# A change to a kernel

A Trainium2 kernel in raw Bass. Each change is traced through the code before it is run; then its result is given, and at the end why.

## The inputs

From the reference program:

~~~python
kernel_name = 'mk_seq_preln_d1_jaxref_r8_30298d'
_drawn_inputs = setup_inputs
def setup_inputs(seed: int=0):
    np.random.seed(seed)
    _w = jnp.asarray
    def _L0_attn_setup():
        import jax, jax.numpy as jnp
        import numpy as np
        D_MODEL = 128
        N_HEADS = 16
        D_HEAD = D_MODEL // N_HEADS
        B, L = (2, 256)
        key = jax.random.key(seed)
        ks = jax.random.split(key, 9)
        s = 1.0 / np.sqrt(D_MODEL)
        inp = {'x': jax.random.normal(ks[0], (B, L, D_MODEL), dtype=jnp.float32)}
        for i, name in enumerate(['wq', 'wk', 'wv', 'wo']):
            inp[name + '_w'] = jax.random.normal(ks[1 + 2 * i], (D_MODEL, D_MODEL), dtype=jnp.float32) * s
            inp[name + '_b'] = jax.random.normal(ks[2 + 2 * i], (D_MODEL,), dtype=jnp.float32) * 0.01
        return inp
    _L0_attn_in = _L0_attn_setup()
    def _L0_ffn_setup():
        import jax, jax.numpy as jnp
        import numpy as np
        NUM_EXPERTS = 8
        TOP_K = 2
        key = jax.random.key(seed)
        ks = jax.random.split(key, 6)
        B, S, D, H, E = (4, 128, 128, 256, NUM_EXPERTS)
        x = jax.random.normal(ks[0], (B, S, D), dtype=jnp.float32)
        Wg = jax.random.normal(ks[1], (D, E), dtype=jnp.float32) * 0.02
        W1 = jax.random.normal(ks[2], (E, D, H), dtype=jnp.float32) * 0.02
        b1 = jax.random.normal(ks[3], (E, H), dtype=jnp.float32) * 0.02
        W2 = jax.random.normal(ks[4], (E, H, D), dtype=jnp.float32) * 0.02
        b2 = jax.random.normal(ks[5], (E, D), dtype=jnp.float32) * 0.02
        return {'x': x, 'Wg': Wg, 'W1': W1, 'b1': b1, 'W2': W2, 'b2': b2}
    _L0_ffn_in = _L0_ffn_setup()
    _d = {'L0_attn_x': _L0_attn_in['x'], 'L0_attn_wq_w': _L0_attn_in['wq_w'], 'L0_attn_wq_b': _L0_attn_in['wq_b'], 'L0_attn_wk_w': _L0_attn_in['wk_w'], 'L0_attn_wk_b': _L0_attn_in['wk_b'], 'L0_attn_wv_w': _L0_attn_in['wv_w'], 'L0_attn_wv_b': _L0_attn_in['wv_b'], 'L0_attn_wo_w': _L0_attn_in['wo_w'], 'L0_attn_wo_b': _L0_attn_in['wo_b'], 'L0_ffn_Wg': _L0_ffn_in['Wg'], 'L0_ffn_W1': _L0_ffn_in['W1'], 'L0_ffn_b1': _L0_ffn_in['b1'], 'L0_ffn_W2': _L0_ffn_in['W2'], 'L0_ffn_b2': _L0_ffn_in['b2']}
    _x0 = _d['L0_attn_x']
    _d['L0_attn_x'] = jax.random.normal(jax.random.fold_in(jax.random.key(seed), 1), (8, 512, 128), dtype=_x0.dtype)
    del _x0
    return _d
def setup_inputs(seed=0):
    import zlib
    import numpy as np
    out = dict(_drawn_inputs(seed))
    spreads = {}
    factors = {'L0_attn_wq_b': 5.877,
     'L0_attn_wk_b': 8.0,
     'L0_attn_wv_b': 8.0,
     'L0_attn_wo_b': 200.0,
     'L0_ffn_Wg': 21.42,
     'L0_ffn_W1': 24.238,
     'L0_ffn_b1': 178.831,
     'L0_ffn_W2': 8.0,
     'L0_ffn_b2': 200.0}
    for name, (base, spread) in spreads.items():
        noise = np.random.default_rng([zlib.crc32(name.encode()), seed]).standard_normal(out[name].shape)
        drawn = base * np.exp(spread * noise) if base else spread * noise
        out[name] = jnp.asarray(drawn.astype(out[name].dtype))
    for name, factor in factors.items():
        out[name] = (out[name] * factor).astype(out[name].dtype)
    return out
~~~

## The kernel

This version passes the check below. Parts that the changes do not touch are left out, as marked.

~~~python
from contextlib import ExitStack
import concourse.bass as bass
from concourse import mybir
ALU = mybir.AluOpType
ACT = mybir.ActivationFunctionType
AX_X = mybir.AxisListType.X
F32 = mybir.dt.float32
BF16 = mybir.dt.bfloat16
I32 = mybir.dt.int32
U32 = mybir.dt.uint32
P = 128
HEADS = 16
DH = P // HEADS
EPS = 1e-5
def wait(eng, sem, value, most=None):
    if isinstance(value, int):
        value = value if most is None else min(value, most)
        if value <= 0:
            return
    eng.wait_ge(sem, value)
def tile_slots(stages, n_tiles):
    lags = [lag for lag, _ in stages]
    for s in range(min(lags), n_tiles + max(lags)):
        for lag, stage in stages:
            if 0 <= s - lag < n_tiles:
                stage(s - lag)
def preln_linear_attention_moe(nc, x, w_qkv, b_qkv, w_o, b_o, w_gate, w1, b1, w2, b2, out):
    B, L, D = x.shape
    E, _, H = w1.shape
    T = L // P
    N = B * T
    TOKENS = N * P
    HC = H // P
    OUTER = D * DH
    K = 2
    ROW = D + 2
    REGION = TOKENS + P
    PAD_BLOCK = E * REGION
    NOWHERE = K * TOKENS
    G = 16
    W = 4
    READ = 8
    STATE_AFTER = 7
    BLOCKS = (K * TOKENS + E * (P - 1)) // P
    EARLY = 5
    FIRST = (K * EARLY * L - E * (P - 1)) // P
    FIRST -= FIRST % READ
    REST = BLOCKS - FIRST
    STEPS = 2
    RING = 4
    OUTER_RING = 4
    QKV_RING = 3 * T
    AHEAD = [range(0, T), range(T, 2 * T), range(2 * T, N)]
    assert D == P and T == 4 and H == HC * P
    with ExitStack() as ctx:
        def sb(name, shape, dt=F32):
            return ctx.enter_context(nc.sbuf_tensor(name, shape, dt))
        def sem(name):
            return ctx.enter_context(nc.semaphore(name))
        dispatched = nc.dram_tensor("dispatched", [PAD_BLOCK + P, ROW], F32, kind="Internal").ap()
        returned = nc.dram_tensor("returned", [K * TOKENS, D], F32, kind="Internal").ap()
        ident = sb("ident", [P, P])
        causal = sb("causal", [P, P])
        earlier = sb("earlier", [P, P], BF16)
        ones = sb("ones", [P, P], BF16)
        headmask = sb("headmask", [P, P])
        expert_no = sb("expert_no", [P, E])
        region_of = sb("region_of", [1, E])
        region_h = sb("region_h", [P, E], BF16)
        block_no = sb("block_no", [1, BLOCKS])
        block_row = sb("block_row", [1, BLOCKS])
        padding = sb("padding", [P, ROW])
        wqkv_sb = sb("wqkv_sb", [P, 3 * D])
        bias_bc = sb("bias_bc", [P, 4 * D])
        bias_high = sb("bias_high", [P, 4 * D], BF16)
        bias_rest = sb("bias_rest", [P, 4 * D])
        bias_middle = sb("bias_middle", [P, 4 * D], BF16)
        bias_parts = sb("bias_parts", [P, 4 * D], BF16)
        wo_sb = sb("wo_sb", [P, D])
        wg_sb = sb("wg_sb", [P, E])
        w1_sb = sb("w1_sb", [P, E * H])
        b1_col = sb("b1_col", [P, E * HC])
        w2_sb = sb("w2_sb", [P, HC, E * D])
        b2_bc = sb("b2_bc", [P, E * D])
        b2_high = sb("b2_high", [P, E * D], BF16)
        b2_middle = sb("b2_middle", [P, E * D], BF16)
        b2_parts = sb("b2_parts", [P, E * D], BF16)
        x_sb = sb("x_sb", [P, N * D])
        eps = sb("eps", [P, 1])
        first_log = sb("first_log", [P, 1])
        log1 = sb("log1", [P, N])
        log2 = sb("log2", [P, N])
        stats = sb("stats", [P, N, 6])
        mv = sb("mv", [P, N, 2])
        norm = sb("norm", [P, N, 2])
        back = sb("back", [P, N * K * D])
        xn = sb("xn", [P, RING, D])
        xnT = sb("xnT", [P, RING, P])
        qT = sb("qT", [P, T, P])
        qkv = sb("qkv", [P, QKV_RING, 3 * D])
        outer = back[:, 0:OUTER_RING * OUTER].rearrange("p (r f) -> p r f", r=OUTER_RING)
# ... lines 102 to 148 left out
        ps = ctx.enter_context(nc.psum_tensor("ps", [P, 8, 512], F32))
# ... lines 150 to 174 left out
        prod_done, o_done, oT_mm, oT_done = sem("prod_done"), sem("o_done"), sem("oT_mm"), sem("oT_done")
        att_mm, x2_done = sem("att_mm"), sem("x2_done")
        mean2_done, spread2_done, log2_done, rstd2_done, norm2_done = (
            sem("mean2_done"), sem("spread2_done"), sem("log2_done"), sem("rstd2_done"), sem("norm2_done"))
# ... lines 179 to 194 left out
        def tile(g):
            return x_sb[:, g * P:(g + 1) * P]
        def states(g):
            return (T - 1) * (g // T) + g % T if g >= 0 else 0
        def returns(t):
            return (BLOCKS - t - 1) // G + 1
        def batches(g):
            return (g + 1) // T if g >= 0 else 0
        def heads(ap):
            return ap.rearrange("p (h a) -> p h a", h=HEADS)
        def bcast(ap):
            return ap.partition_broadcast(P)
# ... lines 207 to 209 left out
        N_FILLS = 6
        N_CONSTS = 8
        block = ctx.enter_context(nc.Block())
        def apart(eng):
            eng.sem_inc(passed, 1)
        def read(engine, numbers, most):
            return nc.values_load_multi_w_load_instructions(
                numbers, engines=[engine], min_val=0, max_val=most,
                skip_runtime_bounds_check_because="the table's steps bound them")[1]
        def block_step(stages, k):
            for lag, stage in stages:
                if 0 <= k - lag < BLOCKS:
                    stage(k - lag)
        def numbers(table, n):
            part, at = (0, n) if n < FIRST else (1, n - FIRST)
            last = min(at + READ, (FIRST, REST)[part])
            return part, table[part][0:1, at:last]
        @block.sync
        def _(sp):
            def load_x(b):
                return sp.dma_start(x_sb[:, b * T * D:(b + 1) * T * D].rearrange("p (t d) -> p t d", t=T), x_t[b])
# ... lines 231 to 247 left out
            def load_block(n):
# ... lines 249 to 256 left out
                if n == 0:
                    sp.wait_ge(dispatch_first, 16 * K * T * EARLY)
                if n == FIRST:
                    sp.wait_ge(pads_done, 16 * (E + 1))
                    sp.wait_ge(dispatch_rest, 16 * K * (N - T * EARLY))
                wait(sp, return_done[n % G], 16 * (n // G))
                sp.dma_start(xt[:, n % G, :], dispatched[bass.ds(row_of[n], P), :]).then_inc(xt_in[n % G], 16)
# ... lines 264 to 272 left out
        def _(pool):
# ... lines 274 to 295 left out
            def outer_product(g):
                if g % 2:
                    return
                wait(pool, qkv_done, g + 1)
                wait(pool, run_done, g + 1 - OUTER_RING)
                k = heads(qkv[:, g % QKV_RING, D:2 * D]).unsqueeze(2).to_broadcast([P, HEADS, DH, DH])
                v = heads(qkv[:, g % QKV_RING, 2 * D:3 * D]).unsqueeze(3).to_broadcast([P, HEADS, DH, DH])
                pool.tensor_tensor(outer[:, g % OUTER_RING, :].rearrange("p (h b a) -> p h b a", h=HEADS, b=DH), k, v,
                                   ALU.mult).then_inc(outer_pool, 1)
                if g == 0:
                    pool.iota(padding[:, D:ROW].bitcast(I32), pattern=[[0, ROW - D]], base=NOWHERE, channel_multiplier=0).then_inc(consts, 1)
                    pool.iota(block_no[:, :], pattern=[[1, BLOCKS]], base=0, channel_multiplier=0,
                              allow_small_or_imprecise_dtypes=True).then_inc(consts, 1)
                    pool.iota(block_row[:, :], pattern=[[P, BLOCKS]], base=0, channel_multiplier=0,
                              allow_small_or_imprecise_dtypes=True).then_inc(consts, 1)
                    pool.memset(one_row[:, :], 1.0).then_inc(consts, 1)
            def dispatch(g):
                wait(pool, slot_done, batches(g - g % T + T - 1))
                wait(pool, rows_done, g + 1)
                wait(pool, chosen_done, g + 1)
                apart(pool)
                for k in range(K):
                    pool.indirect_dma_start(
                        out=dispatched[:, :], out_offset=bass.IndirectOffsetOnAxis(ap=slot[:, g * K + k:g * K + k + 1], axis=0),
                        in_=rows[:, g, k, :], in_offset=None).then_inc(dispatch_first if g < T * EARLY else dispatch_rest, 16)
            def b2_split(g):
                if g == 3:
                    pool.wait_ge(b2_in, 16)
                    pool.memset(b2_parts[:, :], 0.0).then_inc(b2_step, 1)
                    pool.tensor_copy(b2_high[:, :], b2_bc[:, :]).then_inc(b2_step, 1)
                elif g == 5:
                    pool.wait_ge(b2_step, 2)
                    pool.tensor_tensor(b2_bc[:, :], b2_bc[:, :], b2_high[:, :], ALU.subtract).then_inc(b2_step, 1)
                elif g == 7:
                    pool.wait_ge(b2_step, 3)
                    pool.tensor_copy(b2_middle[:, :], b2_bc[:, :]).then_inc(b2_step, 1)
                elif g == 9:
                    pool.wait_ge(b2_step, 4)
                    pool.wait_ge(outer_pool, 5)
                    pool.tensor_copy(b2_parts[0:1, :], b2_high[0:1, :]).then_inc(b2_done, 1)
                    pool.wait_ge(b2_done, 1)
                    pool.tensor_copy(b2_parts[32:33, :], b2_middle[32:33, :]).then_inc(b2_done, 1)
                    pool.wait_ge(b2_done, 2)
                    pool.tensor_tensor(b2_parts[64:65, :], b2_bc[64:65, :], b2_middle[64:65, :], ALU.subtract).then_inc(b2_done, 1)
                    pool.wait_ge(b2_done, 3)
            def send_back(n):
                wait(pool, y_done, n + 1)
                apart(pool)
                pool.indirect_dma_start(
                    out=returned[:, :], out_offset=bass.IndirectOffsetOnAxis(ap=xt[:, n % G, D:D + 1].bitcast(I32), axis=0),
                    in_=y_sb[:, n % G, :], in_offset=None,
                    bounds_check=K * TOKENS - 1, oob_is_err=False).then_inc(return_done[n % G], 16)
            sent = 0
            for s in range(N + 16):
                if s >= 16:
                    dispatch(s - 16)
                if s < N:
                    outer_product(s)
                    b2_split(s)
                more = 2 if s == T * (EARLY + 1) + 15 else 1 if s >= T * (EARLY + 1) + 16 else 0
                for _ in range(more):
                    send_back(sent)
                    sent += 1
            for n in range(sent, BLOCKS):
                send_back(n)
        @block.scalar
        def _(act):
            act.wait_ge(bias_step, 1)
            for part in range(3):
                act.dma_start(bias_bc[32 * part:32 * part + 1, 0:3 * D], b_qkv.rearrange("(one n) -> one n", one=1)).then_inc(bias_in, 16)
                act.dma_start(bias_bc[32 * part:32 * part + 1, 3 * D:4 * D], b_o.rearrange("(one n) -> one n", one=1)).then_inc(bias_in, 16)
            act.wait_ge(eps_done, 1)
            act.preload_act_table_set("natural_log_exp_and_others")
            act.activation(first_log[:, :], eps[:, :], ACT.Ln).then_inc(first_done, 1)
            def deviation1(n):
                own = AHEAD[n]
                act.wait_ge(stats_done, own.stop)
                act.activation(log1[:, own.start:own.stop], mv[:, own.start:own.stop, 1], ACT.Ln, bias=eps[:, 0:1]).then_inc(log1_done, 1)
                act.wait_ge(log1_done, n + 1)
                act.activation(norm[:, own.start:own.stop, 0], log1[:, own.start:own.stop], ACT.Exp, scale=-0.5).then_inc(rstd_done, 1)
            def deviations_ahead(g):
                if g == 0 or g == 3:
                    deviation1(1 if g == 0 else 2)
            def mean2_out(g):
                wait(act, x2_done, g + 1)
                act.activation(unread[:, 0, :], tile(g), ACT.Identity, scale=-1.0 / D,
                               accum_out=mean2[:, g:g + 1]).then_inc(mean2_done, 1)
            def spread2_out(g):
                wait(act, mean2_done, g + 1)
                act.activation(unread[:, 1, :], tile(g), ACT.Square, bias=mean2[:, g:g + 1],
                               accum_out=spread2[:, g:g + 1]).then_inc(spread2_done, 1)
            def variance_log2(g):
                wait(act, spread2_done, g + 1)
                act.activation(log2[:, g:g + 1], spread2[:, g:g + 1], ACT.Ln, bias=eps[:, 0:1], scale=1.0 / D).then_inc(log2_done, 1)
            def scale2_out(g):
                wait(act, log2_done, g + 1)
                act.activation(norm2[:, g, 0:1], log2[:, g:g + 1], ACT.Exp, scale=-0.5).then_inc(rstd2_done, 1)
            def shift2_out(g):
                wait(act, rstd2_done, g + 1)
                act.activation(norm2[:, g, 1:2], mean2[:, g:g + 1], ACT.Identity, scale=norm2[:, g, 0:1]).then_inc(norm2_done, 1)
            def chosen(g):
                if g % T < T - 1:
                    return
                b = g // T
                wait(act, ids_done, 1)
                wait(act, grec_done, b + 1)
                for u in range(T):
                    act.activation(rows[:, g + 1 - T + u, :, D + 1], top[:, u, 0:K], ACT.Identity,
                                   scale=grec[:, u:u + 1]).then_inc(chosen_done, 1)
            def normalize(g):
                wait(act, norm_done, 1 + (g >= AHEAD[1].start) + (g >= AHEAD[2].start))
                wait(act, T1_done, g + 1 - RING)
                act.activation(xn[:, g % RING, :], tile(g), ACT.Identity, bias=norm[:, g, 1:2],
                               scale=norm[:, g, 0:1]).then_inc(xn_done, 1)
            def xnT_out(g):
                wait(act, T1_done, g + 1)
                wait(act, qkv_mm, g + 1 - RING)
                act.activation(xnT[:, g % RING, :], ps_T1, ACT.Identity).then_inc(xnT_done, 1)
            def qkv_out(g):
                old = g - QKV_RING
                wait(act, qkv_mm, g + 1)
                wait(act, outer_pool, old // 2 + 1)
                wait(act, outer_dve, (old + 1) // 2)
                wait(act, prod_done, old + 1)
                wait(act, kv_done, states(old - old % T + T - 1))
                act.activation(qkv[:, g % QKV_RING, :], ps_qkv, ACT.Identity).then_inc(qkv_done, 1)
            def exponentials(g):
                if g % T < T - 1:
                    return
                wait(act, shift_done, batches(g))
                wait(act, topi_done, g + 1 - T)
                wait(act, gsum_done, batches(g) - 1)
                act.activation(expd[:, :, :], shifted[:, :, :], ACT.Exp).then_inc(exp_done, 1)
            def rows_out(g):
                wait(act, norm2_done, g + 1)
                wait(act, x2_done, g + 1)
                act.activation(rows[:, g, :, 0:D], tile(g).unsqueeze(1).to_broadcast([P, K, D]), ACT.Identity,
                               bias=norm2[:, g, 1:2], scale=norm2[:, g, 0:1]).then_inc(rows_done, 1)
            def qT_out(g):
                if g % T == 0:
                    return
                wait(act, qT_mm, states(g))
                wait(act, oT_mm, g + 1 - T)
                act.activation(qT[:, g % T, :], ps_qT, ACT.Identity).then_inc(qT_done, 1)
            def oT_out(g):
                wait(act, oT_mm, g + 1)
                wait(act, att_mm, g + 1 - RING)
                act.activation(oT[:, g % RING, :], ps_oT, ACT.Identity).then_inc(oT_done, 1)
            def xn2T_out(g):
                wait(act, T2_done, g + 1)
                wait(act, lg_mm, g + 1 - RING)
                act.activation(xn2T[:, g % RING, :], ps_T2, ACT.Identity).then_inc(xn2T_done, 1)
            bias_at = {}
            def bias_registers(n):
                if n % READ == 0:
                    part, at = numbers(b1_at, n)
                    act.wait_ge(table_done[part], 3)
                    bias_at.update(enumerate(read(mybir.EngineType.Activation, at, (E - 1) * HC), n))
            def xT_out(n):
                wait(act, TX_done, n + 1)
                wait(act, h_mm, n + 1 - W)
                act.activation(xT[:, n % W, :], ps_x, ACT.Identity).then_inc(xT_done, 1)
            def hT_out(n):
                wait(act, h_mm, n + 1)
                wait(act, y_mm, n + 1 - W)
                if n == 0:
                    act.wait_ge(w_ffn, (2 + HC) * 16)
                for c in range(HC):
                    act.activation(hT[:, n % W, c, :], ps_h[n % 2][:, c * P:(c + 1) * P], ACT.Relu,
                                   bias=b1_col[:, bass.ds(bias_at[n] + c, 1)]).then_inc(hT_done, 1)
            block_stages = [(1, xT_out), (3, hT_out), (-3, bias_registers)]
            tile_stages = [(10, mean2_out), (12, exponentials), (10, spread2_out), (0, qkv_out), (10, variance_log2), (11, xn2T_out), (10, scale2_out),
                           (-1, xnT_out), (10, shift2_out), (6, qT_out), (10, rows_out), (-2, normalize), (7, oT_out), (13, chosen),
                           (-2, deviations_ahead)]
            deviation1(0)
            k = -3
            for s in range(-2, N + 13):
                for lag, stage in tile_stages:
                    if 0 <= s - lag < N:
                        stage(s - lag)
                if s >= N + 4:
                    for _ in range(STEPS):
                        block_step(block_stages, k)
                        k += 1
            for k in range(k, BLOCKS + 3):
                block_step(block_stages, k)
            for b in range(B):
                act.wait_ge(both_added, b + 1)
                act.dma_start(out_t[b], x_sb[:, b * T * D:(b + 1) * T * D].rearrange("p (t d) -> p t d", t=T)).then_inc(stored, 16)
        @block.vector
        def _(dve):
            dve.memset(bias_bc[:, :], 0.0).then_inc(bias_step, 1)
            dve.memset(eps[:, :], EPS).then_inc(eps_done, 1)
            dve.memset(ident[:, :], 0.0).then_inc(fills, 1)
            dve.memset(causal[:, :], 1.0).then_inc(fills, 1)
            dve.memset(headmask[:, :], 1.0).then_inc(fills, 1)
            dve.memset(earlier[:, :], 1.0).then_inc(fills, 1)
            dve.memset(region_h[:, :], 0.0).then_inc(fills, 1)
            dve.memset(padding[:, :], 0.0).then_inc(fills, 1)
            dve.memset(ones[:, :], 1.0).then_inc(bias_done, 1)
            dve.memset(bias_parts[:, :], 0.0).then_inc(bias_step, 1)
            dve.memset(picked[:, 0, T, :], 0.0).then_inc(before_done, 1)
            def mean1_out(b):
                own = range(b * T, (b + 1) * T)
                dve.wait_ge(x_in[b], 16)
                for g in own:
                    dve.bn_stats(stats[:, g, :], tile(g)).then_inc(stats_raw, 1)
                for g in own:
                    dve.wait_ge(stats_raw, g + 1)
                    dve.bn_aggr(mv[:, g, :], stats[:, g, :]).then_inc(stats_done, 1)
            def scale1_out(n):
                own = AHEAD[n]
                dve.wait_ge(rstd_done, n + 1)
                dve.scalar_tensor_tensor(out=norm[:, own.start:own.stop, 1], in0=mv[:, own.start:own.stop, 0], scalar=-1.0,
                                         in1=norm[:, own.start:own.stop, 0], op0=ALU.mult, op1=ALU.mult).then_inc(norm_done, 1)
            def scales_ahead(g):
                if g == 0:
                    scale1_out(2)
            def add_residual(g):
                wait(dve, att_mm, g + 1)
                dve.tensor_tensor(tile(g), ps_att, tile(g), ALU.add).then_inc(x2_done, 1)
            def outer_product(g):
                if g % 2 == 0:
                    return
                wait(dve, qkv_done, g + 1)
                wait(dve, run_done, g + 1 - OUTER_RING)
                k = heads(qkv[:, g % QKV_RING, D:2 * D]).unsqueeze(2).to_broadcast([P, HEADS, DH, DH])
                v = heads(qkv[:, g % QKV_RING, 2 * D:3 * D]).unsqueeze(3).to_broadcast([P, HEADS, DH, DH])
                dve.tensor_tensor(outer[:, g % OUTER_RING, :].rearrange("p (h b a) -> p h b a", h=HEADS, b=DH), k, v,
                                  ALU.mult).then_inc(outer_dve, 1)
            def attend(g):
                wait(dve, run_done, g + 1)
                wait(dve, qkv_done, g + 1)
                wait(dve, o_done, g - 1)
                q = heads(qkv[:, g % QKV_RING, 0:D]).unsqueeze(2).to_broadcast([P, HEADS, DH, DH])
                run = ps_run[g % 2].rearrange("p u f -> p (u f)").rearrange("p (h b a) -> p h b a", h=HEADS, b=DH)
                dve.tensor_tensor(prod[:, g % 2, :].rearrange("p (h b a) -> p h b a", h=HEADS, b=DH), run, q,
                                  ALU.mult).then_inc(prod_done, 1)
            def state_out(g):
                if g % T == 0:
                    return
                wait(dve, kv_done, states(g))
                wait(dve, oT_mm, g + 1 - T)
                dve.tensor_tensor(state[:, g % T, :], ps_state, headmask[:, :], ALU.mult).then_inc(state_done, 1)
            def attend_sum(g):
                wait(dve, prod_done, g + 1)
                wait(dve, oT_mm, g + 1 - RING)
                dve.tensor_reduce(o_sb[:, g % RING, :], prod[:, g % 2, :].rearrange("p (f a) -> p f a", a=DH),
                                  AX_X, ALU.add).then_inc(o_done, 1)
            def over_e(ap):
                return ap[:, :].unsqueeze(2).to_broadcast([P, T, E])
            def softmax_start(g):
                if g % T < T - 1:
                    return
                wait(dve, lg_mm, g + 1)
                dve.tensor_reduce(gmax[:, :], ps_lg, AX_X, ALU.max).then_inc(gmax_done, 1)
                wait(dve, gmax_done, batches(g))
                dve.tensor_tensor(shifted[:, :, :], ps_lg, over_e(gmax), ALU.subtract).then_inc(shift_done, 1)
            def softmax_end(g):
# ... lines 555 to 575 left out
                wait(dve, pick_done, b + 1)
                with nc.allow_low_precision("zero or one is exact in bfloat16"):
                    dve.tensor_reduce(picked[:, b, 0:T, :], pick[:, :, :, :].rearrange("p t k e -> p t e k"),
                                      AX_X, ALU.add).then_inc(picked_done, 1)
# ... lines 580 to 584 left out
            def places(g):
                if g % T < T - 1:
                    return
                b = g // T
                wait(dve, place_mm, b + 1)
                dve.tensor_tensor(place_of[:, :, :, :], pick[:, :, :, :], ps_place.unsqueeze(2).to_broadcast([P, T, K, E]),
                                  ALU.mult).then_inc(placeof_done, 1)
                wait(dve, placeof_done, b + 1)
                with nc.allow_low_precision("a single term of each sum is not zero"):
                    dve.tensor_reduce(slot[:, b * T * K:(b + 1) * T * K].rearrange("p (t k) -> p t k", t=T), place_of[:, :, :, :],
                                      AX_X, ALU.add).then_inc(slot_done, 1)
# ... lines 596 to 615 left out
            def step(ins):
                nonlocal steps
                steps += 1
                ins.then_inc(table_step, 1)
                dve.wait_ge(table_step, steps)
            def experts_of(i):
                dve.tensor_scalar(w1_at[i][:, :], expert_f[i][:, :], float(E - 1), float(H), ALU.min, ALU.mult).then_inc(table_done[i], 1)
                dve.tensor_scalar(b1_at[i][:, :], expert_f[i][:, :], float(E - 1), float(HC), ALU.min, ALU.mult).then_inc(table_done[i], 1)
                dve.tensor_scalar(w2_at[i][:, :], expert_f[i][:, :], float(E - 1), float(D), ALU.min, ALU.mult).then_inc(table_done[i], 1)
            def blocks_of(i, m, ends):
                step(dve.tensor_tensor(past[i][:, :, :], block_no[:, 0:m].unsqueeze(2).to_broadcast([1, m, E]),
                                       ends[:, :].unsqueeze(1).to_broadcast([1, m, E]), ALU.is_ge))
                step(dve.tensor_reduce(expert_f[i][:, :], past[i][:, :, :], AX_X, ALU.add))
                experts_of(i)
                step(dve.tensor_tensor(skipped[i][:, :, :], past[i][:, :, :], jump[i][:, :].unsqueeze(1).to_broadcast([1, m, E]),
                                       ALU.mult))
                step(dve.tensor_reduce(row_f[i][:, :], skipped[i][:, :, :], AX_X, ALU.add))
            def count_first():
                dve.wait_ge(cnt_mm, 1)
                dve.tensor_copy(cnt_i[:, :], ps_cnt).then_inc(cnt_read, 1)
            def first_table():
                dve.wait_ge(consts, N_CONSTS)
                dve.wait_ge(cnt_read, 1)
                step(dve.tensor_scalar(cnt_i[:, :], cnt_i[:, :], P.bit_length() - 1, None, ALU.arith_shift_right))
                step(dve.tensor_copy(n_full[:, :], cnt_i[:, :]))
                step(dve.tensor_tensor_scan(end_full[:, :], one_row[:, :], n_full[:, :], 0.0, ALU.mult, ALU.add))
                step(dve.tensor_scalar(jump[0][:, :], n_full[:, :], -float(P), float(REGION), ALU.mult, ALU.add))
                blocks_of(0, FIRST, end_full)
                step(dve.tensor_tensor(row_f[0][:, :], row_f[0][:, :], block_row[:, 0:FIRST], ALU.add))
                dve.tensor_scalar(row_at[0][:, :], row_f[0][:, :], float(PAD_BLOCK), None, ALU.min).then_inc(table_done[0], 1)
            def left_by_first():
                step(dve.memset(end_first[:, 0:1], 0.0))
                step(dve.memset(in_first[:, E:E + 1], 0.0))
                step(dve.tensor_scalar(end_first[:, 1:E + 1], end_full[:, :], float(FIRST), None, ALU.min))
                step(dve.tensor_tensor(in_first[:, 0:E], end_first[:, 1:E + 1], end_first[:, 0:E], ALU.subtract))
                step(dve.tensor_tensor(ahead[:, :], in_first[:, 1:E + 1], in_first[:, 0:E], ALU.subtract))
                step(dve.tensor_scalar(ahead[:, :], ahead[:, :], float(P), float(REGION), ALU.mult, ALU.add))
                step(dve.tensor_scalar(first_base[:, :], in_first[:, 0:1], float(P), None, ALU.mult))
            def rest_table():
                dve.wait_ge(cnt_mm, 2)
                dve.tensor_tensor(end_row[:, :], ps_cnt, region_of[0:1, :], ALU.add).then_inc(end_row_done, 1)
                step(dve.tensor_scalar(cnt_i[:, :], ps_cnt, float(P - 1), None, ALU.add))
                step(dve.tensor_scalar(cnt_i[:, :], cnt_i[:, :], P.bit_length() - 1, None, ALU.arith_shift_right))
                step(dve.tensor_copy(n_blocks[:, :], cnt_i[:, :]))
                step(dve.tensor_tensor(n_rest[:, :], n_blocks[:, :], in_first[:, 0:E], ALU.subtract))
                step(dve.tensor_tensor_scan(end_rest[:, :], one_row[:, :], n_rest[:, :], 0.0, ALU.mult, ALU.add))
                step(dve.scalar_tensor_tensor(out=jump[1][:, :], in0=n_rest[:, :], scalar=-float(P), in1=ahead[:, :],
                                              op0=ALU.mult, op1=ALU.add))
                blocks_of(1, REST, end_rest)
                step(dve.scalar_tensor_tensor(out=row_f[1][:, :], in0=row_f[1][:, :], scalar=first_base[:, 0:1], in1=block_row[:, 0:REST],
                                              op0=ALU.add, op1=ALU.add))
                dve.tensor_scalar(row_at[1][:, :], row_f[1][:, :], float(PAD_BLOCK), None, ALU.min).then_inc(table_done[1], 1)
            w1_from = {}
            def registers(n):
                if n % READ == 0:
                    part, at = numbers(w1_at, n)
                    dve.wait_ge(table_done[part], 3)
                    w1_from.update(enumerate(read(mybir.EngineType.DVE, at, (E - 1) * H), n))
            def w1_out(n):
                if n == 0:
                    dve.wait_ge(w_ffn, (2 + HC) * 16)
                wait(dve, h_mm, n + 1 - W)
                dve.tensor_copy(w1_of[:, n % W, :], w1_sb[:, bass.ds(w1_from[n], H)]).then_inc(w1_done, 1)
            def y_weighted(n):
                wait(dve, y_mm, n + 1)
                wait(dve, return_done[n % G], 16 * (n // G))
                dve.tensor_scalar(y_sb[:, n % G, :], ps_y, xt[:, n % G, D + 1:D + 2], None, ALU.mult).then_inc(y_done, 1)
            block_stages = [(5, y_weighted), (0, w1_out), (-3, registers)]
            tile_stages = [(5, add_residual), (9, softmax_end), (1, attend_sum), (8, softmax_start), (0, attend), (0, scales_ahead),
                           (9, places), (2, state_out), (-2, outer_product)]
            k = -3
            for s in range(-2, N + 9):
                for lag, stage in tile_stages:
                    if 0 <= s - lag < N:
                        stage(s - lag)
                    if s == N and stage is add_residual:
                        count_first()
                if s == N:
                    first_table()
                elif s == N + 3:
                    left_by_first()
                if s > N:
                    for _ in range(STEPS):
                        block_step(block_stages, k)
                        k += 1
            for _ in range(2 * STEPS):
                block_step(block_stages, k)
                k += 1
            rest_table()
            for k in range(k, BLOCKS + 5):
                block_step(block_stages, k)
            for b in range(B):
                x2_b = x_sb[:, b * T * D:(b + 1) * T * D].rearrange("p (t d) -> p t d", t=T)
                y_b = back[:, b * T * K * D:(b + 1) * T * K * D].rearrange("p (t k d) -> p t k d", t=T, k=K)
                dve.wait_ge(back_in[b], 16)
                dve.tensor_tensor(x2_b, x2_b, y_b[:, :, 0, :], ALU.add).then_inc(first_added, 1)
                dve.wait_ge(first_added, b + 1)
                dve.tensor_tensor(x2_b, x2_b, y_b[:, :, 1, :], ALU.add).then_inc(both_added, 1)
        @block.tensor
        def _(pe):
            def transpose1(g):
                wait(pe, xn_done, g + 1)
                wait(pe, xnT_done, g)
                wait(pe, oT_done, g - 8)
                pe.transpose(ps_T1, xn[:, g % RING, :], ident[:, :]).then_inc(T1_done, 1)
            def project(g):
                wait(pe, xnT_done, g + 1)
                wait(pe, qkv_done, g)
                wait(pe, shift_done, batches(g - 12))
                pe.matmul(ps_qkv, xnT[:, g % RING, :], wqkv_sb[:, :], start=True, stop=False)
                wait(pe, bias_done, 4)
                pe.matmul(ps_qkv, ones[:, :], bias_parts[:, 0:3 * D], start=False, stop=True).then_inc(qkv_mm, 1)
            def q_transposed(g):
                if g % T == 0:
                    return
                wait(pe, qkv_done, g + 1)
                wait(pe, xnT_done, g + 7, N)
                wait(pe, qT_done, states(g) - 1)
                wait(pe, xn2T_done, g - 5)
                pe.transpose(ps_qT, qkv[:, g % QKV_RING, 0:D], ident[:, :]).then_inc(qT_mm, 1)
            def sum_state(g):
                if g % T == 0:
                    return
                u = g - 1
                if g == 1:
                    pe.wait_ge(expert_done, 1)
                wait(pe, qkv_done, g)
                wait(pe, state_done, states(g) - 1)
                pe.matmul(ps_state, qkv[:, u % QKV_RING, D:2 * D], qkv[:, u % QKV_RING, 2 * D:3 * D],
                          start=(u % T == 0), stop=True, skip_group_check=True).then_inc(kv_done, 1)
            def running_sums(g):
                wait(pe, outer_dve if g % 2 else outer_pool, g // 2 + 1)
                wait(pe, prod_done, g - 1)
                if g == 0:
                    pe.wait_ge(masks_done, 1)
                for u in range(2):
                    mm = pe.matmul(ps_run[g % 2][:, u, :], causal[:, :], outer[:, g % OUTER_RING, 512 * u:512 * (u + 1)],
                                   start=True, stop=True)
                mm.then_inc(run_done, 1)
            def o_transposed(g):
                wait(pe, o_done, g + 1)
                wait(pe, oT_done, g)
                wait(pe, qT_done, states(min(g + 1, N - 1)))
                wait(pe, xn2T_done, g - 3)
                mm = pe.matmul(ps_oT, o_sb[:, g % RING, :], ident[:, :], start=True, stop=(g % T == 0))
                if g % T:
                    wait(pe, state_done, states(g))
                    mm = pe.matmul(ps_oT, state[:, g % T, :], qT[:, g % T, :], start=False, stop=True)
                mm.then_inc(oT_mm, 1)
            def project_out(g):
                wait(pe, oT_done, g + 1)
                wait(pe, x2_done, g)
                if g == N - T:
                    pe.wait_ge(cnt_read, 1)
                if g == 0:
                    pe.wait_ge(w_o_in, 16)
                pe.matmul(ps_att, oT[:, g % RING, :], wo_sb[:, :], start=True, stop=False)
                pe.matmul(ps_att, ones[:, :], bias_parts[:, 3 * D:4 * D], start=False, stop=True).then_inc(att_mm, 1)
            def transpose2(g):
                wait(pe, rows_done, g + 1)
                wait(pe, oT_done, g + 4, N)
                wait(pe, xn2T_done, g)
                pe.transpose(ps_T2, rows[:, g, 0, 0:D], ident[:, :]).then_inc(T2_done, 1)
            def gate(g):
                wait(pe, xn2T_done, g + 1)
                wait(pe, qkv_done, g + 12, N)
                wait(pe, shift_done, batches(g - 1))
                if g == 0:
                    pe.wait_ge(w_g_in, 16)
                pe.matmul(ps_lg[:, g % T, :], xn2T[:, g % RING, :], wg_sb[:, :], start=True, stop=True).then_inc(lg_mm, 1)
            def rank(g):
                if g % T < T - 1:
                    return
                b = g // T
                if b == 0:
                    pe.wait_ge(consts, 4)
                wait(pe, picked_done, b + 1)
                wait(pe, before_done, b + 1)
                wait(pe, x2_done, g + 5, N)
                wait(pe, placeof_done, b)
                pe.matmul(ps_place, earlier[:, :], picked[:, b, 0:T, :], start=True, stop=False, skip_group_check=True)
                for u in range(T - 1):
                    pe.matmul(ps_place[:, u + 1:T, :], ones[:, :],
                              picked[:, b, u, :].unsqueeze(1).to_broadcast([P, T - 1 - u, E]),
                              start=False, stop=False, skip_group_check=True)
                pe.matmul(ps_place, ones[:, :], picked[:, b, T, :].unsqueeze(1).to_broadcast([P, T, E]),
                          start=False, stop=False, skip_group_check=True)
                pe.matmul(ps_place, ones[:, :], region_h[:, :].unsqueeze(1).to_broadcast([P, T, E]),
                          start=False, stop=True, skip_group_check=True).then_inc(place_mm, 1)
            pe.wait_ge(ident_done, 1)
            pe.wait_ge(w_qkv_in, 16)
            def count(b):
                pe.wait_ge(before_done, b + 1)
                pe.wait_ge(placeof_done, b)
                pe.matmul(ps_cnt, ones[:, 0:1], picked[:, b, T, :], start=True, stop=True).then_inc(cnt_mm, 1)
            w2_from = {}
            def registers(n):
                if n % READ == 0:
                    part, at = numbers(w2_at, n)
                    pe.wait_ge(table_done[part], 3)
                    w2_from.update(enumerate(read(mybir.EngineType.PE, at, (E - 1) * D), n))
            def transpose_x(n):
                if n == 0:
                    pe.wait_ge(prod_done, N)
                pe.wait_ge(xt_in[n % G], 16 * (n // G + 1))
                wait(pe, xT_done, n)
                pe.transpose(ps_x, xt[:, n % G, 0:D], ident[:, :]).then_inc(TX_done, 1)
            def hidden(n):
                wait(pe, xT_done, n + 1)
                wait(pe, w1_done, n + 1)
                wait(pe, hT_done, HC * (n - 1))
                for c in range(HC):
                    mm = pe.matmul(ps_h[n % 2][:, c * P:(c + 1) * P], w1_of[:, n % W, c * P:(c + 1) * P], xT[:, n % W, :],
                                   start=True, stop=True)
                mm.then_inc(h_mm, 1)
            def output(n):
                if n == 0:
                    pe.wait_ge(w_ffn, (2 + HC) * 16)
                    pe.wait_ge(b2_done, 3)
                wait(pe, hT_done, HC * (n + 1))
                wait(pe, y_done, n)
                for c in range(HC):
                    pe.matmul(ps_y, hT[:, n % W, c, :], w2_sb[:, c, bass.ds(w2_from[n], D)], start=(c == 0), stop=False)
                pe.matmul(ps_y, ones[:, :], b2_parts[:, bass.ds(w2_from[n], D)], start=False, stop=True).then_inc(y_mm, 1)
            block_stages = [(2, hidden), (0, transpose_x), (4, output), (-3, registers)]
            tile_stages = [(3, running_sums), (11, gate), (5, q_transposed), (7, o_transposed), (5, sum_state), (-1, project),
                           (-2, transpose1), (10, transpose2), (7, project_out), (12, rank)]
            k = -3
            for s in range(-2, N + 12):
                if s == N + 3:
                    pe.wait_ge(x2_done, N - T)
                    count(EARLY)
                for lag, stage in tile_stages:
                    if 0 <= s - lag < N:
                        stage(s - lag)
                if s >= N + 4:
                    for _ in range(STEPS):
                        block_step(block_stages, k)
                        k += 1
            for _ in range(STEPS):
                block_step(block_stages, k)
                k += 1
            count(B)
            for k in range(k, BLOCKS + 4):
                block_step(block_stages, k)
_OUT = (8, 512, 128)
def kernel(L0_attn_x, L0_attn_wq_w, L0_attn_wq_b, L0_attn_wk_w, L0_attn_wk_b, L0_attn_wv_w, L0_attn_wv_b,
           L0_attn_wo_w, L0_attn_wo_b, L0_ffn_Wg, L0_ffn_W1, L0_ffn_b1, L0_ffn_W2, L0_ffn_b2):
    import numpy as np
    import concourse.bacc as bacc
    from concourse.bass_utils import run_bass_kernel_spmd
    arrays = {
        "x": L0_attn_x,
        "w_qkv": np.concatenate([np.asarray(w).T for w in (L0_attn_wq_w, L0_attn_wk_w, L0_attn_wv_w)], axis=1),
        "b_qkv": np.concatenate([np.asarray(b) for b in (L0_attn_wq_b, L0_attn_wk_b, L0_attn_wv_b)]),
        "w_o": np.asarray(L0_attn_wo_w).T,
        "b_o": L0_attn_wo_b,
        "w_gate": L0_ffn_Wg,
        "w1": L0_ffn_W1,
        "b1": np.asarray(L0_ffn_b1).reshape(-1, 128).T,
        "w2": L0_ffn_W2,
        "b2": np.asarray(L0_ffn_b2).reshape(-1),
    }
    arrays = {name: np.ascontiguousarray(a) for name, a in arrays.items()}
    nc = bacc.Bacc("TRN2", target_bir_lowering=False, num_devices=1)
    args = {name: nc.dram_tensor(name, a.shape, mybir.dt.from_np(a.dtype), kind="ExternalInput").ap()
            for name, a in arrays.items()}
    out = nc.dram_tensor("out", _OUT, F32, kind="ExternalOutput").ap()
    preln_linear_attention_moe(nc, out=out, **args)
    result = run_bass_kernel_spmd(nc, [arrays], core_ids=[0])
    return result.results[0]["out"]
~~~

## The check

Each version is built for the chip and then run in the instruction-level simulator with its race detector on. The run must end, and the outputs must be finite and agree with the reference within bounds. A version can fail by a data race, a semaphore race, a deadlock, NaN or inf, wrong values, a read of memory that it has not written, or a refusal by the build. The simulator fills memory that was never written with NaN and refuses most reads of bytes that still belong to an earlier tile. The race detector takes semaphore waits and drains, with what follows from them, as order. Queue order serves between TensorE's matmuls and transposes, except in the row-tile case below; on another engine it does not order a compute instruction's write after an earlier compute instruction's read, whatever the distance. It also counts as data races, when nothing orders them, two engines on one PSUM bank and 32-partition quadrant, reads included; two matmuls from different row tiles of one tiling mode into one bank and quadrant; and two Pool instructions in which different Q7 cores both read or both write the same 16 partitions, the cores being counted from each operand's start partition. A wait on an engine's compute instruction covers its earlier compute instructions. Most reads of SBUF or PSUM bytes last written under another tensor's name are refused, padding included.

## Change 1, to the kernel above

~~~diff
--- before.py
+++ after.py
@@ -46,7 +46,9 @@
     FIRST = (K * EARLY * L - E * (P - 1)) // P
     FIRST -= FIRST % READ
     REST = BLOCKS - FIRST
-    STEPS = 2
+    STEPS = 3
+    FIRST_COUNT = N
+    BLOCKS_FROM = N + 4
     RING = 4
     OUTER_RING = 4
     QKV_RING = 3 * T
@@ -352,7 +354,8 @@
                 if s < N:
                     outer_product(s)
                     b2_split(s)
-                more = 2 if s == T * (EARLY + 1) + 15 else 1 if s >= T * (EARLY + 1) + 16 else 0
+                batch_after = T * (EARLY + 1) + 15
+                more = 2 if batch_after <= s <= batch_after + T else 1 if s > batch_after else 0
                 for _ in range(more):
                     send_back(sent)
                     sent += 1
@@ -468,12 +471,15 @@
                            (-1, xnT_out), (10, shift2_out), (6, qT_out), (10, rows_out), (-2, normalize), (7, oT_out), (13, chosen),
                            (-2, deviations_ahead)]
             deviation1(0)
-            k = -3
+            k = 0
             for s in range(-2, N + 13):
                 for lag, stage in tile_stages:
                     if 0 <= s - lag < N:
                         stage(s - lag)
-                if s >= N + 4:
+                if s == BLOCKS_FROM - 1:
+                    for before in (-3, -2, -1):
+                        block_step(block_stages, before)
+                if s >= BLOCKS_FROM:
                     for _ in range(STEPS):
                         block_step(block_stages, k)
                         k += 1
@@ -683,22 +689,25 @@
             block_stages = [(5, y_weighted), (0, w1_out), (-3, registers)]
             tile_stages = [(5, add_residual), (9, softmax_end), (1, attend_sum), (8, softmax_start), (0, attend), (0, scales_ahead),
                            (9, places), (2, state_out), (-2, outer_product)]
-            k = -3
+            k = 0
             for s in range(-2, N + 9):
                 for lag, stage in tile_stages:
                     if 0 <= s - lag < N:
                         stage(s - lag)
-                    if s == N and stage is add_residual:
+                    if s == FIRST_COUNT - 3 and stage is add_residual:
                         count_first()
-                if s == N:
+                if s == FIRST_COUNT - 2:
                     first_table()
                 elif s == N + 3:
                     left_by_first()
-                if s > N:
+                if s == BLOCKS_FROM - 4:
+                    for before in (-3, -2, -1):
+                        block_step(block_stages, before)
+                if s > BLOCKS_FROM - 4:
                     for _ in range(STEPS):
                         block_step(block_stages, k)
                         k += 1
-            for _ in range(2 * STEPS):
+            for _ in range(4):
                 block_step(block_stages, k)
                 k += 1
             rest_table()
@@ -765,7 +774,7 @@
             def project_out(g):
                 wait(pe, oT_done, g + 1)
                 wait(pe, x2_done, g)
-                if g == N - T:
+                if g == FIRST_COUNT - 7:
                     pe.wait_ge(cnt_read, 1)
                 if g == 0:
                     pe.wait_ge(w_o_in, 16)
@@ -840,19 +849,22 @@
             block_stages = [(2, hidden), (0, transpose_x), (4, output), (-3, registers)]
             tile_stages = [(3, running_sums), (11, gate), (5, q_transposed), (7, o_transposed), (5, sum_state), (-1, project),
                            (-2, transpose1), (10, transpose2), (7, project_out), (12, rank)]
-            k = -3
+            k = 0
             for s in range(-2, N + 12):
-                if s == N + 3:
-                    pe.wait_ge(x2_done, N - T)
+                if s == FIRST_COUNT:
+                    pe.wait_ge(x2_done, FIRST_COUNT - 7)
                     count(EARLY)
                 for lag, stage in tile_stages:
                     if 0 <= s - lag < N:
                         stage(s - lag)
-                if s >= N + 4:
+                if s == BLOCKS_FROM - 1:
+                    for before in (-3, -2, -1):
+                        block_step(block_stages, before)
+                if s >= BLOCKS_FROM:
                     for _ in range(STEPS):
                         block_step(block_stages, k)
                         k += 1
-            for _ in range(STEPS):
+            for _ in range(2):
                 block_step(block_stages, k)
                 k += 1
             count(B)
~~~

### Trace

1. The hunks, in order.
   - Constants: `STEPS = 3`, `FIRST_COUNT = N`, `BLOCKS_FROM = N + 4`.
   - Pool: the number of `send_back` calls per slot (`y_done`, `return_done`).
   - ACT: `k` starts at 0, and steps -3, -2, -1 run in slot `BLOCKS_FROM - 1`.
   - DVE: `count_first`, `first_table` and the block steps move (`cnt_i`, `ps_cnt`, `table_done[0]`, `w1_of`, `y_sb`). The tail before `rest_table` is a literal 4.
   - PE, `project_out`: the `cnt_read` wait moves.
   - PE, loop: `count(EARLY)` moves and its `x2_done` threshold changes. Steps -3 to -1 are split off, and the tail is a literal 2.

2. Constants. B=8, T=4, N=32, E=8, HC=2, K=2. BLOCKS = (8192+1016)//128 = 71. FIRST = (5120-1016)//128 = 32, already a multiple of 8, so REST = 39. FIRST_COUNT = 32 and BLOCKS_FROM = 36.

3. Split steps. With k=-3 only the stage of lag -3 is in range, giving `registers(0)`. k=-2 and -1 give `registers(1)` and `registers(2)`, which do nothing because `n % READ` is not 0. k=0 then gives `registers(3)`. No n is skipped or repeated, and n=8 is read at k=5.

4. Early count on PE, s=32. `pe.wait_ge(x2_done, 25)` means `add_residual(0..24)` are done. `count(5)` waits `before_done` 6 and `placeof_done` 5.
   - `project_out(24)` was issued at PE s=31.
   - `add_residual(24)` is at DVE s=29, and `count_first` follows it there.
   - Batch 4 (g=19) has `softmax_end` and `places` at DVE s=28. The `before_done` increment is in left-out lines, but softmax_end(23) was after the count in the old order too (DVE s=32, behind `add_residual`), so the old count also needed only batches through 4.
   - `rank(19)` is at PE s=31 and waits `x2_done` 24, from DVE s=28.

   Can PE up to s=31 need DVE work behind `count_first`? `project_out(24)` needs 24 residuals, `running_sums(28)` takes the Pool product and `prod_done` 27, and `gate(20)` needs `shift_done` 5 from DVE s=27. None lies behind it, so there is no cycle.

5. Does `ps_cnt` collide in its PSUM bank? The skill's PSUM page makes a PE write beside a DVE read in one bank and quadrant an error. The declaration is left out. The waits point to the `ps_att`/`ps_place` bank: `project_out` is what waits `cnt_read`.
   - Before the count, `x2_done` 25 covers the last `ps_att` read and `placeof_done` 5 covers the last `ps_place` read.
   - After it, `project_out(25)` at s=32 waits `if g == FIRST_COUNT - 7: pe.wait_ge(cnt_read, 1)`, and 32-7=25 is the first writer.
   - `rank(23)` at s=35 comes later in PE order.

   The same triple held at 28 in the old code. A clear by `start=True` hurts no open group, since each `rank` and `project_out` closes its own.

6. Table timing. `first_table` runs at the end of DVE s=30 and waits `cnt_read` 1 from s=29. DVE `registers(0)` is at s=32, and PE and ACT read at s=35, all behind `table_done[part]` ≥ 3. `left_by_first` at s=35 still follows. The table values depend on batches 0 to 4 only, so they do not change. The SP load can start sooner, but for n=0 it waits `dispatch_first` 16·2·4·5 = 640, so the rows exist. The remaining SP lines and the placing of `xt` are left out.

7. DVE steps. s=33..40 give k=0..23, the tail gives 24..27, then `rest_table` runs. Register group 32 is read at k=29, after the table.
   PE: s=36..43 give 0..23, the tail 24 and 25, then `count(8)`, then 26 onward.
   DVE k=27 has `y_weighted(22)`, needing `output(22)` at PE k=26. That is behind `count(8)`, so is there a cycle? `count(8)` waits `before_done` 9 and `placeof_done` 8, both from DVE s=40 or earlier, before the block steps of that slot. PE waits for table 1 only at k=29. No cycle. Old pair: DVE last 16 against PE 15, the same distance.

8. Three steps in a slot. DVE k=3j+2 at s=33+j needs `output(k-5)` at PE k-1=3j+1, in PE s=36+j behind that slot's tile stages. Those need `project_out(29+j)`: `x2_done` 29+j, from `add_residual(28+j)` at DVE s=33+j, ahead of the blocks. `rank(24+j)` needs `picked_done` from the same DVE slot, also ahead.
   Per step, `hidden(k-2)` needs ACT k-1 and DVE k-2, `transpose_x(k)` needs ACT k, `output(k-4)` needs ACT k-1 and DVE k. ACT k needs PE k-1, and DVE k needs PE k-1. The dependence always descends.

9. PSUM handover to blocks: `transpose_x(0)` at PE s=36 waits `prod_done` 32, from `attend(31)` at DVE s=31. `hidden(0)` and `output(0)` follow it on PE. The ring of `w1_of` still waits `h_mm` n-3, and `hT` waits `y_mm` n-3.

10. Pool. `batch_after` = 39. s=39..43 send two each (0..9), and s=44..47 one each (10..13). The rest, 14..70, follow, so each block is sent once.
   Faster blocks now wrap the ring of 16 inside the tile loop. `dispatch(28)` at Pool s=44 waits `chosen_done` 29 from ACT s=44, behind ACT k=0..23. ACT k=23 has `xT_out(22)`, needing `transpose_x(22)`, hence `load_block(22)`, which waits `return_done[6]` ≥ 16. `send_back(6)` is at Pool s=42, ahead of `dispatch(28)`. With the old rate it would be at s=44, behind that dispatch; the new counts place it in time.
   `rank(31)` at PE s=43 stands behind PE k≤20, needing `send_back(4)` at Pool s=41, whose earlier `dispatch(25)` needs `chosen(27)` at ACT s=40, behind k≤11. No wrap there.

11. Do the sends themselves stall? `send_back(9)` at Pool s=43 needs `y_weighted(9)` at DVE k=14, s=37, and PE k=13, s=40: loads up to 13 need no return. `send_back(13)` at s=47 needs PE k=17, whose load 17 needs `send_back(1)`. All dispatches are issued by s=47, before `load_block(32)` needs `dispatch_rest`. `y_weighted(17)` at DVE s=40 needs `send_back(1)`. The chain is acyclic.

12. Forecast. No printed access loses its wait. The riskiest new access is the earlier `ps_cnt` write and read, closed by `x2_done` 25, `placeof_done` 5 and the `cnt_read` wait at g=25. The ring wrap is closed by `send_back(6)` at Pool s=42. The residue of doubt is the left-out SP loop and buffer declarations. A pass is expected.

Verdict before the run: it passes the check (chance of passing: 85 in 100).

### Result

The version passed the check. It also gave the right result on a Trainium2 chip.

## Why change 1 passed

A near version deadlocked:

~~~text
DeadlockException: Deadlock detected!
simulate(): machine quiescent with 5 timeline(s) still parked — deadlock:
  Core 0: DVE waits for an instruction of its own.
  Core 0: DVE is stuck at I-5148 (TensorLoad, kernel.py:218): rest_table_done (Sem178) is 0 and must be >= 3. DVE I-5175 (TensorScalarPtr, kernel.py:628) would add 1, but comes 10 instructions after this wait, on the same engine; 3 more instructions would add to it.
[cut]
~~~

From that version to this one:

~~~diff
--- before.py
+++ after.py
@@ -708,5 +708,5 @@
                         block_step(block_stages, k)
                         k += 1
-            for _ in range(2 * STEPS):
+            for _ in range(4):
                 block_step(block_stages, k)
                 k += 1
@@ -865,5 +865,5 @@
                         block_step(block_stages, k)
                         k += 1
-            for _ in range(STEPS):
+            for _ in range(2):
                 block_step(block_stages, k)
                 k += 1
~~~

The change could most easily break where DVE's block steps approach `rest_table()`. At k=29 the stage of lag -3 runs `registers(32)`. Since FIRST is 32, `numbers` gives part 1 and the engine meets `dve.wait_ge(table_done[part], 3)`. The increments of that semaphore come from DVE itself, in `experts_of(1)` and the last line of `rest_table`, so step 29 must come after `rest_table()`.

In this version the slots s=33..40 run k=0..23, and `for _ in range(4):` adds 24..27. `rest_table()` follows, and k=29 comes after it.

The near version had `range(2 * STEPS)` with STEPS at 3, so six steps, k=24..29, preceded the table. Its message shows the result: a DVE TensorLoad waits for `rest_table_done` >= 3 at 0, while the TensorScalarPtr that would add 1 comes 10 instructions later on the same engine. `table_done[1]` is very likely that semaphore. In the old kernel STEPS was 2 and k began at -3, so the same expression ended at k=16.

The deciding rule comes from the code and the message: an engine cannot pass a wait whose needed increments stand later in its own stream. A pass on a Trainium2 chip is reported as well.

The trace in hindsight. The forecast was right. Step 7 decided it: it placed DVE's tail at 24..27 and the read of group 32 at k=29, after the table. One false number there: "Old pair: DVE last 16 against PE 15". Old PE ran -3..12 in eight slots and 13, 14 in its tail, so its last was 14; the distance was 2, as 27 against 25 is now. Step 5 inferred the bank of `ps_cnt` from waits, its declaration being left out; steps 6, 10 and 11 rested in part on SP's load loop, also left out. The pass settles those doubts for this version. Step 10's recount of the ring wrap holds: `send_back(6)` falls at Pool s=42, against s=44 under the old counts.

To carry over. When a step rate is raised in a software pipeline whose engine also builds a table it later reads, recount the last step run before the table is built, including the register prefetch that runs three steps ahead, and check tails written as multiples of the rate.
